# A change to a kernel

A Trainium2 kernel in raw Bass. Each change is traced through the code before it is run; then its result is given, and at the end why.

## The inputs

From the reference program:

~~~python
kernel_name = 'mk_decoder_preln_d2_seqx_r8_d2a8e2'
~~~

The reference program's inputs, by name, type and shape:

~~~text
x: float32 [16, 128, 128]
ctx_512: float32 [16, 120, 64]
L0_attn_W_in: float32 [128, 512]
L0_attn_W_delta: float32 [256, 256]
L0_attn_b_delta: float32 [256]
L0_attn_W_B: float32 [256, 16]
L0_attn_W_C: float32 [256, 16]
L0_attn_A_log: float32 [256, 16]
L0_attn_D_param: float32 [256]
L0_attn_W_out: float32 [256, 128]
L0_xattn_Wq: float32 [128, 128]
L0_xattn_bq: float32 [128]
L0_xattn_Wk: float32 [64, 128]
L0_xattn_bk: float32 [128]
L0_xattn_Wv: float32 [64, 128]
L0_xattn_bv: float32 [128]
L0_ffn_w_router: float32 [128, 8]
L0_ffn_w1: float32 [8, 128, 256]
L0_ffn_w3: float32 [8, 128, 256]
L0_ffn_w2: float32 [8, 256, 128]
L0_ffn_sw1: float32 [128, 256]
L0_ffn_sw3: float32 [128, 256]
L0_ffn_sw2: float32 [256, 128]
L1_attn_omega: float32 [1, 1, 256]
L1_attn_Win: float32 [512, 128]
L1_attn_Wl: float32 [256, 256]
L1_attn_bl: float32 [256]
L1_attn_Wv: float32 [256, 256]
L1_attn_bv: float32 [256]
L1_attn_Wout: float32 [128, 256]
L1_xattn_Wq: float32 [128, 128]
L1_xattn_bq: float32 [128]
L1_xattn_Wk: float32 [64, 128]
L1_xattn_bk: float32 [128]
L1_xattn_Wv: float32 [64, 128]
L1_xattn_bv: float32 [128]
L1_xattn_Wo: float32 [128, 128]
L1_xattn_bo: float32 [128]
L1_ffn_gate_wi: float32 [128, 512]
L1_ffn_gate_bi: float32 [512]
L1_ffn_gate_wo: float32 [512, 128]
L1_ffn_gate_bo: float32 [128]
L1_ffn_exp_wi: float32 [8, 128, 512]
L1_ffn_exp_bi: float32 [8, 512]
L1_ffn_exp_wo: float32 [8, 512, 128]
L1_ffn_exp_bo: float32 [8, 128]
~~~

## The kernel

This version passes the check below. Parts that the changes do not touch are left out, as marked.

~~~python
import numpy as np
import concourse.bass as bass
from concourse import mybir
from contextlib import ExitStack
F32 = mybir.dt.float32
BF16 = mybir.dt.bfloat16
F32R = mybir.dt.float32r
ALU = mybir.AluOpType
ACT = mybir.ActivationFunctionType
AX = mybir.AxisListType
P = 128
B, T, D = 16, 128, 128
N = B * T
GB = 4
NG = B // GB
GT = GB * T
DI = 256
HI = DI // P
NS = 16
LK, DC = 120, 64
E = 8
H0 = 256
M0 = H0 // P
# ... lines 24 to 33 left out
NC = T // C4
KG = GB * NC
SPAN = 8
NSPAN = NC // SPAN
DRIVE = 4
# ... lines 39 to 44 stand in the diff
        def sb(name, shape, dt=F32):
            return ctx.enter_context(nc.sbuf_tensor(name, shape, dt))
        def sem(name):
            return ctx.enter_context(nc.semaphore(name))
        ps = ctx.enter_context(nc.psum_tensor("ps", [P, 8, GT], F32))
        X = sb("X", [P, B, D])
# ... lines 51 to 63 left out
        negA = sb("negA", [P, HI, NS])
# ... lines 65 to 69 left out
        coef = sb("coef", [P, 4, HI])
# ... lines 71 to 74 left out
        for name, shape in (
            ("W_in", [P, 4, P]), ("W_delta", [P, HI, DI]), ("b_delta", [P, HI]), ("W_BC", [P, HI, 2 * NS]),
            ("A_log", [P, HI, NS]), ("D_param", [P, HI]), ("W_out", [P, HI, D]),
            ("Wq0", [P, P]), ("bq0", [P, 1]), ("Wk0", [DC + 1, P]), ("Wv0", [DC + 1, P]), ("ctxT", [DC + 1, B, LK]),
            ("router0", [P, E]),
            ("omega", [P, HI]), ("Win1", [P, 4, P]), ("Wl", [P, HI, DI]), ("bl", [P, HI]), ("Wv", [P, HI, DI]),
            ("bv", [P, HI]), ("Wout1", [P, HI, D]),
            ("Wq1", [P, P]), ("bq1", [P, 1]), ("Wk1", [DC + 1, P]), ("Wv1", [DC + 1, P]), ("Wo1", [P, P]),
            ("bo1", [1, P]),
            ("gate_wi", [P, M1, P]), ("gate_bi", [P, M1]), ("gate_wo", [P, M1, D]), ("gate_bo", [1, D]),
# ... lines 85 to 87 left out
        ew0 = sb("ew0", [P, 2, 3, M0 * P])
        with nc.sbuf_tensor("R", [P, 4, 2, 2 * GT], F32) as R:
            pass
        sb("over_R0", [P, 2, 2 * GT])
        xhl = sb("xhl", [P, 2, N], F32R)
        whl = sb("whl", [P, 2, 2, GT], F32R)
        with nc.sbuf_tensor("G", [P, 6, HI, N], F32) as G:
# ... lines 95 to 97 left out
        kz = sb("kz", [P, 2, 2, HQ * LK], F32R)
        ew1 = R[:, 0, :, :].rearrange("p s (w n) -> p s w n", w=2)
        S = {}
        for name in (
            "x_in0", "x_in1", "x_in2", "x_in3", "w_win", "w_mamba", "w_ctx", "w_lru", "w_att", "w_gate", "w_e0a", "w_e0b", "w_e1a", "w_e1b", "out_sent",
            "const", "const_rest", "dve_step", "act_step", "pool_step",
            "ln_stats", "ln_scale", "ln_xn_a", "ln_xn_b", "ln_tr", "ln_xnT", "ln_lo", "w_upper", "w_split",
            "in_mm", "in_silu", "dl_mm", "delta", "column0", "du", "bc_mm", "bc_split",
            "diag_ready", "b_bcast", "c_bcast", "decay", "b_copied", "drive", "scanned", "hc", "hc_pool", "c_copied", "y_acc", "y_gated", "a_out", "a_res",
            "q_mm", "q_ev", "k_mm", "k_ev", "v_mm", "v_ev", "sc_mm", "sc_max", "sc_exp", "pt_mm", "pt_ev", "pv_mm", "pv_res",
# ... lines 108 to 115 left out
            "up1_mm", "act1", "hid1", "down1", "res1", "coef_done", "coef_sp", "omega_sp",
# ... lines 117 to 121 left out
            def __call__(self, ins):
                self.n += 1
                ins.then_inc(self.s, 1)
                self.eng.wait_ge(self.s, self.n)
        block = ctx.enter_context(nc.Block())
# ... lines 127 to 132 stand in the diff
            else:
                eng.wait_ge(S["hc"], n_dve(i))
        SPLIT = (0, 2, 3, 5)
        PARTS = ((0, 0), (0, 1), (1, 0))
        ln_bank = lambda i, g: g + 4 * (i in (2, 5))
        wslot = lambda n: (n + 1) % 2
        N_E0, N_WIN1, N_GATE, N_E1 = 1, E + 2, E + 3, E + 4
        gcols = lambda g: slice(g * GT, (g + 1) * GT)
        gb = lambda g: slice(g * GB, (g + 1) * GB)
# ... lines 142 to 156 stand in the diff
        hidr = G[:, 4, :, :].rearrange("p h (s n) -> p (h s) n", n=2 * GT)
        pair = G[:, 5, 0, :].rearrange("p (k b e f) -> p k b e f", k=2, b=B, e=E)
        gl = G[:, 3, 0, :].rearrange("p (b d) -> p b d", b=B)
        top = G[:, 3, 1, 0:B * 8].rearrange("p (b k) -> p b k", b=B)
        cwT = G[0:E, 5, 1, :].rearrange("p (b t) -> p b t", b=B)
        xi, z1, lam, vv, nb, ww = (GBUF(i) for i in range(6))
# ... lines 163 to 188 left out
        def y_out(g, h):
            if h == 0:
                return r0[:, gcols(g)]
            return (R[:, 2, 0, :] if g < 2 else R[:, 3, 1, :])[:, g % 2 * GT:(g % 2 + 1) * GT]
# ... lines 193 to 199 left out
        khl = R[:, 2:4, :, :].rearrange("p i s n -> p i (s n)")[:, :, 0:B * LK].rearrange("p i (b k) -> p i b k", b=B)
        v1S = G[:, 1, 0, :].rearrange("p (b d) -> p b d", b=B)
        p1 = G[:, 2, 0, 0:NH * LK].rearrange("p (h k) -> p h k", h=NH)
        e1 = G[:, 2, 1, 0:NH * LK].rearrange("p (h k) -> p h k", h=NH)
        eT = G[:, 3, :, :].rearrange("p s (h q) -> p s h q", h=NH)
        vz = G[:, 4, 0, 0:2 * HQ * P].rearrange("p (s j c) -> p s j c", s=2, j=HQ)
        oT = G[:, 4, 1, 0:P]
        bo_b = G[:, 4, 1, P:2 * P]
        rsum = G[:, 4, 1, 2 * P:3 * P]
        omask = G[:, 4, 1, 3 * P:4 * P].rearrange("p (j m) -> p j m", j=HQ)
        def bank(i, n=1):
            return ps[:, i:i + n, :]
        by_position = lambda ap: ap.rearrange("p (b c i) -> p i c b", b=GB, i=C4)
        @block.sync
        def _(sp):
            for g in range(NG):
                sp.dma_start(X[:, gb(g), :], a["x"].rearrange("b t d -> t b d")[:, gb(g), :]).then_inc(S[f"x_in{g}"], 16)
# ... lines 217 to 226 left out
            load("w_ctx", (("ctxT", a["ctxT"]), ("Wq0", a["Wq0"]), ("bq0", a["bq0"]), ("Wk0", a["Wk0"]),
# ... lines 228 to 235 left out
            def expert0(slot, s, w1, w3, w2):
                sp.dma_start(ew0[:, slot, 0, :], w1).then_inc(S[s], 16)
                sp.dma_start(ew0[:, slot, 1, :], w3).then_inc(S[s], 16)
                sp.dma_start(ew0[:, slot, 2, :].rearrange("p (m n) -> p m n", m=M0), half(w2)).then_inc(S[s], 16)
# ... lines 240 to 255 left out
            for g in range(NG):
                sp.wait_ge(S["res1"], NG * (E - 1) + g + 1)
                sp.dma_start(out.rearrange("b t d -> t b d")[:, gb(g), :], X[:, gb(g), :]).then_inc(S["out_sent"], 16)
            sp.wait_ge(S["out_sent"], 16 * NG)
        @block.gpsimd
        def _(pool):
            step = Chain(pool, S["pool_step"])
            gp = nc.gpsimd
            def ln_scale(i, groups=range(NG)):
                for g in groups:
                    pool.wait_ge(S["ln_stats"], i * NG + g + 1)
                    step(gp.tensor_tensor(rstd[:, gb(g)], small[:, 0, gb(g)], mhalf[:, gb(g)], ALU.pow))
                    gp.tensor_tensor(shift[:, gb(g)], nmean[:, gb(g)], rstd[:, gb(g)], ALU.mult).then_inc(S["ln_scale"], 1)
# ... lines 269 to 275 left out
            ln_scale(0)
# ... lines 277 to 292 left out
            def drive(i):
                if i % NS == 0:
                    pool.wait_ge(S["du"], i // NS + 1)
                pool.wait_ge(S["b_copied"], i + 1)
                if i >= 3:
                    pool.wait_ge(S["scanned"], i - 2)
                gp.tensor_tensor(halves(dBu[i % 3]), duT[:, :, gcols(i // NS)],
                                 Bsb[:, i % 4:i % 4 + 1, :].broadcast_to([P, HI, GT]), ALU.mult).then_inc(S["drive"], 1)
            def pool_hc(i):
                k = n_pool(i) - 1
                pool.wait_ge(S["scanned"], i + 1)
# ... lines 304 to 306 left out
                gp.tensor_tensor(halves(hC[i % 3]), halves(hst[i % 3]),
                                 Csb[:, k % 2:k % 2 + 1, :].broadcast_to([P, HI, GT]), ALU.mult).then_inc(S["hc_pool"], 1)
            for i in range(3):
                drive(i)
            for i in range(NG * NS):
                if i + 3 < NG * NS:
                    drive(i + 3)
# ... lines 314 to 320 stand in the diff
                    pool.wait_ge(S["up_mm"], M0 * NG * (e - 1))
# ... lines 322 to 327 stand in the diff
            pool.wait_ge(S["w_lru"], 16 * 6)
            pool.wait_ge(S["up_mm"], M0 * NG * E)
            split(N_WIN1, w["Win1"][:].rearrange("p m n -> p (m n)"))
            ln_scale(3)
            pool.wait_ge(S["xz_ev"], 1)
            for g in range(NG):
# ... lines 334 to 336 left out
                if g == 1:
                    pool.wait_ge(S["xz_ev"], 4 * NG)
                    gp.memset(cp[:, 0:GT], 0.0)
                elif g >= 2:
                    pool.wait_ge(S["dots_mm"], 2 * g - 2)
                pool.wait_ge(S["nb_done"], g + 1)
                N = pos(nb, g)
# ... lines 344 to 360 left out
            def drive_of(q):
# ... lines 362 to 364 left out
                step(gp.tensor_tensor(d, d, sk.unsqueeze(1).broadcast_to([P, HI, C4 * NG, GB * DRIVE]), ALU.mult))
# ... lines 366 to 382 left out
            ln_scale(4)
# ... lines 384 to 388 left out
            def keys(b):
                if b >= 2:
                    pool.wait_ge(S["hs_mm"], 2 * (b - 1))
                for i in range(2):
                    ins = gp.tensor_tensor(kz[:, b % 2, i, :].rearrange("p (j k) -> p j k", j=HQ),
                                           khl[:, i, b, :].unsqueeze(1).broadcast_to([P, HQ, LK]),
                                           hmask[:].unsqueeze(2).broadcast_to([P, HQ, LK]), ALU.mult)
                ins.then_inc(S["kz_ready"], 1)
            pool.wait_ge(S["hk_lo"], NG)
            keys(0)
# ... lines 399 to 401 left out
            gp.tensor_tensor(X[:], X[:], bo_b.unsqueeze(1).broadcast_to([P, B, D]), ALU.add).then_inc(S["bo_add"], 1)
            for b in range(B):
                if b + 1 < B:
                    keys(b + 1)
                if b >= 2:
                    pool.wait_ge(S["hv_sum"], b - 1)
                for j in range(HQ):
                    ins = gp.tensor_copy(vz[0:LK, b % 2, j].rearrange("p (r i d) -> p r i d", r=4, i=HQ)[:, :, j, :],
                                         v1S[0:LK, b, :].rearrange("p (r i d) -> p r i d", r=4, i=HQ)[:, :, j, :])
                ins.then_inc(S["vz_ready"], 1)
                if b % GB == GB - 2 and b > GB:
                    ln_scale(5, (b // GB - 1,))
            pool.wait_ge(S["w_gate"], 16 * 6)
            split(N_GATE, w["gate_wi"][:].rearrange("p m n -> p (m n)"))
            def split_e1(e):
# ... lines 417 to 419 left out
                elif e == 1:
                    pool.wait_ge(S["gu_mm"], M1 * NG)
                split(N_E1 + e, ew1[:, e % 2, 0])
            ln_scale(5, (NG - 1,))
# ... lines 424 to 426 left out
        def _(act):
            sc = nc.scalar
            step = Chain(act, S["act_step"])
            def normalize(i, g):
                act.wait_ge(S["ln_scale"], i * NG + g + 1)
                for b in range(g * GB, g * GB + GB // 2):
                    ins = sc.activation(xn[:, b, :], X[:, b, :], ACT.Identity, scale=rstd[:, b:b + 1], bias=shift[:, b:b + 1])
                ins.then_inc(S["ln_xn_a"], 1)
            def copy_xnT(i, g):
                act.wait_ge(S["ln_tr"], i * NG + g + 1)
                src = bank(ln_bank(i, g))[:, 0, :]
                if i == 2:
                    sc.copy(xnT[:, gcols(g)], src)
                if i == 3:
                    sc.copy(row(xhl[:, 0], g).rearrange("p i (c b) -> p i c b", b=GB), by_position(src)).then_inc(S["ln_xnT"], 1)
                else:
                    sc.copy((xhl[:, 0] if i in SPLIT else xnT)[:, gcols(g)], src).then_inc(S["ln_xnT"], 1)
            def layer_norm(i):
                for g in range(NG + 1):
                    if g < NG:
                        normalize(i, g)
                    if g:
                        copy_xnT(i, g - 1)
            for g in range(NG):
                normalize(0, g)
                if 1 <= g < NG - 1:
                    copy_xnT(0, g - 1)
                if g == 0:
                    act.wait_ge(S["w_win"], 16)
                    sc.copy(whl[:, wslot(0), 0], w["W_in"][:].rearrange("p m n -> p (m n)")).then_inc(S["w_upper"], 1)
            act.wait_ge(S["w_mamba"], 16 * 7)
            step(sc.activation(negA[:].rearrange("p h n -> p (h n)"), w["A_log"][:].rearrange("p h n -> p (h n)"), ACT.Exp))
            sc.mul(negA[:].rearrange("p h n -> p (h n)"), negA[:].rearrange("p h n -> p (h n)"), -1.0)
            for g in range(NG):
                if g >= 1 and g + 1 < NG:
                    copy_xnT(0, g + 1)
                for m in range(4):
                    act.wait_ge(S["in_mm"], 4 * g + m + 1)
                    dst = uT if m < HI else zT
                    sc.activation(dst[:, m % HI, gcols(g)], bank(4 + m)[:, 0, :], ACT.Silu).then_inc(S["in_silu"], 1)
            def b_copy(i):
# ... lines 468 to 470 left out
                sc.copy(Bsb[:, i % 4, :], bank(4)[:, 0, :]).then_inc(S["b_copied"], 1)
            def c_copy(i):
                k = n_pool(i) - 1
                act.wait_ge(S["c_bcast"], i + 1)
# ... lines 475 to 480 stand in the diff
                    act.wait_ge(S["dl_mm"], HI * g + m + 1)
                    sc.activation(dT[:, m, gcols(g)], bank(2 * (g % 2) + m)[:, 0, :], ACT.Softplus,
                                  bias=w["b_delta"][:, m:m + 1]).then_inc(S["delta"], 1)
                    if g == NG - 1:
                        b_copy(m)
            for g in range(NG):
                act.wait_ge(S["delta"], HI * (g + 1))
                for n in range(NS):
                    i, j = g * NS + n, n % 2
                    if i >= 2:
                        act.wait_ge(S["scanned"], i - 1)
                    else:
                        act.wait_ge(S["column0"], i + 1)
                    for m in range(HI):
                        sc.activation(
                            bank(2 * j + m)[:, 0, :].rearrange("p (b t) -> p b t", b=GB)[:, :, 1:T],
                            dT[:, m, gcols(g)].rearrange("p (b t) -> p b t", b=GB)[:, :, 1:T], ACT.Exp,
                            scale=negA[:, m, n:n + 1]).then_inc(S["decay"], 1)
                    if i + 2 < NG * NS:
# ... lines 500 to 505 stand in the diff
            def keys_and_values(i, k_copy, v_copy):
                for g in range(NG):
                    normalize(i, g)
                    k_copy(g)
                    if g:
                        copy_xnT(i, g - 1)
# ... lines 512 to 534 stand in the diff
                    act.wait_ge(S["up_mm"], k + 1)
# ... lines 536 to 545 stand in the diff
                    copy_xnT(2, NG - 2 + i)
                if i == 3:
                    act.wait_ge(S["rt_sub"], 1)
                    sc.activation(router[:, 1, :, :], router[:, 0, :, :], ACT.Exp).then_inc(S["rt_exp"], 1)
            for g in range(NG):
                normalize(3, g)
                if g == NG - 2:
                    for c in range(NG - 1):
                        copy_xnT(3, c)
            act.wait_ge(S["coef_done"], 1)
            def xz_copy(g):
                for m in range(4):
                    act.wait_ge(S["xz_mm"], 4 * g + m + 1)
                    sc.copy(row((xi if m < HI else z1)[:, m % HI], g), mix(bank(4 + m)[:, 0, :])).then_inc(S["xz_ev"], 1)
            def carry_last(g):
                act.wait_ge(S["w_done"], g + 1)
                sc.copy(pos(wc, g)[:, :, 3], pos(ww, g)[:, :, 3]).then_inc(S["w3_done"], 1)
            def e_copy(g):
                act.wait_ge(S["dots_mm"], 2 * g + 2)
                sc.copy(row(cp, g)[:, 1:C4], e_psum(g).rearrange("p (i k) -> p i k", k=KG)).then_inc(S["e_ev"], 1)
            xz_copy(0)
            copy_xnT(3, NG - 1)
            xz_copy(1)
            for g in range(NG):
                for m in range(HI):
                    act.wait_ge(S["l_mm"], HI * g + m + 1)
                    sc.activation(row(lam[:, m], g), mix(bank(m)[:, 0, :]), ACT.Sigmoid, bias=w["bl"][:, m:m + 1])\
                        .then_inc(S["l_ev"], 1)
                for m in range(HI):
                    act.wait_ge(S["v2_mm"], HI * g + m + 1)
                    sc.activation(row(vv[:, m], g), mix(bank(2 - 2 * m)[:, 0, :]), ACT.Identity, bias=w["bv"][:, m:m + 1])\
# ... lines 577 to 580 left out
                sc.activation(sq[:, g % 2], pos(vv, g), ACT.Square).then_inc(S["sq_done"], 1)
                for m in range(HI):
                    act.wait_ge(S["l_ev"], HI * g + m + 1)
                    sc.activation(row(lam[:, m], g), row(lam[:, m], g), ACT.Exp, scale=coef[:, 2, m:m + 1])\
# ... lines 585 to 592 left out
            for m in range(HI):
                sc.activation(z1[:, m, :], z1[:, m, :], ACT.Silu).then_inc(S["z_silu"], 1)
            def last_local(c):
                if c >= 2:
                    act.wait_ge(S["r_h"], c - 1)
                sc.copy(ws[:, c % 2, :, :, C4 + 1].rearrange("p h (g b) -> p h g b", b=GB), ends(gl3, c)).then_inc(S["g3_in"], 1)
            def h_copy(r, q):
                act.wait_ge(S["h_read" if q == 0 else "h_done"], r + 1)
                for i in (2 * q, 2 * q + 1):
                    ins = sc.copy(parts(vv)[:, :, i, :, span_cols(r)], h_span(i))
                ins.then_inc(S["h_ev"], 1)
            for m in range(HI):
                sc.mul(w["Wout1"][:, m, :], w["Wout1"][:, m, :], -1.0).then_inc(S["z_silu"], 1)
# ... lines 606 to 608 left out
            for c in range(NC):
# ... lines 610 to 614 left out
                sc.copy(s_sb.rearrange("p (q k) -> p q k", k=KG)[:, :, GB * c:GB * c + GB],
# ... lines 616 to 628 left out
            def v1_copy(g):
                act.wait_ge(S["hv_mm"], g + 1)
                sc.copy(v1S[0:LK, gb(g), :], bank(4 + g)[0:LK, 0, :].rearrange("p (b d) -> p b d", b=GB)).then_inc(S["hv_ev"], 1)
# ... lines 632 to 634 left out
            sc.copy(bo_b, bank(0)[:, 0, 0:P]).then_inc(S["bo_ev"], 1)
            for g in range(NG):
                act.wait_ge(S["hq_mm"], g + 1)
                sc.activation(qhl[:, 0, gcols(g)], bank(4 + g)[:, 0, :], ACT.Identity, bias=w["bq1"][:, 0:1]).then_inc(S["hq_ev"], 1)
            for b in range(B):
                for q in range(2):
# ... lines 641 to 645 left out
                    sc.activation(e1[:, hh, :], p1[:, hh, :], ACT.Exp, scale=float(DK) ** -0.5).then_inc(S["hs_exp"], 1)
                    if b >= 2:
                        act.wait_ge(S["hd_mm"], b - 1)
                    for r in (2 * q, 2 * q + 1):
                        act.wait_ge(S["ht_mm"], 4 * b + r + 1)
                        sc.copy(eT[0:LK, b % 2, HQ * r:HQ * r + HQ, :].rearrange("p h q -> p (h q)"),
                                bank(4 + r % 2)[0:LK, 0, :]).then_inc(S["ht_ev"], 1)
# ... lines 653 to 678 left out
        def _(dve):
            v = nc.vector
            step = Chain(dve, S["dve_step"])
            def ln_stats(i, g):
                bs = range(g * GB, (g + 1) * GB)
                for b in bs:
                    ins = v.bn_stats(stats[:, b, :], X[:, b, :])
                step(ins)
                for b in bs:
                    ins = v.bn_aggr(mv[:, b, :], stats[:, b, :])
                step(ins)
                v.tensor_scalar(nmean[:, gb(g)], mv[:, gb(g), 0], -1.0, None, ALU.mult)
                v.tensor_scalar(small[:, 0, gb(g)], mv[:, gb(g), 1], EPS, None, ALU.add).then_inc(S["ln_stats"], 1)
            def ln_norm(i, g):
                dve.wait_ge(S["ln_scale"], i * NG + g + 1)
                for b in range(g * GB + GB // 2, (g + 1) * GB):
                    ins = v.tensor_scalar(xn[:, b, :], X[:, b, :], mv[:, b, 0:1], rstd[:, b:b + 1], ALU.subtract, ALU.mult)
                ins.then_inc(S["ln_xn_b"], 1)
            def ln_lower(i, g):
                dve.wait_ge(S["ln_xnT"], i * NG + g + 1)
                src = bank(ln_bank(i, g))[:, 0, :]
                if i == 3:
                    lo, hi = (row(xhl[:, j], g).rearrange("p i (c b) -> p i c b", b=GB) for j in (1, 0))
                    v.tensor_tensor(lo, by_position(src), hi.bitcast(F32), ALU.subtract).then_inc(S["ln_lo"], 1)
                else:
                    v.tensor_tensor(xhl[:, 1, gcols(g)], src, xhl[:, 0, gcols(g)].bitcast(F32), ALU.subtract).then_inc(S["ln_lo"], 1)
            def layer_norm(i, complete, beside=lambda g: None):
                for g in range(NG + 2):
                    if g < NG:
                        complete(g)
                        ln_stats(i, g)
                    if 1 <= g <= NG:
                        ln_norm(i, g - 1)
                    if g >= 2 and i in SPLIT:
                        ln_lower(i, g - 2)
                    if g >= 2:
                        beside(g - 2)
# ... lines 716 to 723 left out
            def weigh(val, cw):
# ... lines 725 to 728 left out
                return v.tensor_tensor(cw, router[:, 4], small[:, 1, :].unsqueeze(2).broadcast_to([P, B, E]), ALU.mult)
# ... lines 730 to 735 left out
            for g in range(NG + 2):
                if g < NG:
                    x_ready(g)
                    ln_stats(0, g)
                if 1 <= g <= NG:
                    ln_norm(0, g - 1)
                if g == 2:
                    split_W_in()
                if g >= 2:
                    ln_lower(0, g - 2)
# ... lines 746 to 749 left out
            def bc_split(g):
                dve.wait_ge(S["bc_mm"], g + 1)
                psBC = bank(4 + g)[0:2 * NS, 0, :]
                rem = yT[0:2 * NS, 0, gcols(g)]
                mid = yT[0:2 * NS, 1, gcols(g)].bitcast(BF16)[:, 0:GT]
# ... lines 755 to 773 left out
            def scan(i):
# ... lines 775 to 779 left out
                v.tensor_tensor_scan(hst[i % 3], bank(2 * j, 2).rearrange("p h n -> p (h n)"), dBu[i % 3], 0.0,
                                     ALU.mult, ALU.add).then_inc(S["scanned"], 1)
            def gate_y(g):
                dve.wait_ge(S["y_acc"], (g + 1) * NS)
                v.tensor_tensor(yT[:, :, gcols(g)], bank(6, 2), zT[:, :, gcols(g)], ALU.mult).then_inc(S["y_gated"], 1)
            scan(0)
            for i in range(NG * NS):
                g, n = divmod(i, NS)
                if i + 1 < NG * NS:
                    scan(i + 1)
                if not on_pool(i):
                    dve.wait_ge(S["scanned"], i + 1)
                    dve.wait_ge(S["c_bcast"], i + 1)
                    if i >= 3:
# ... lines 794 to 803 stand in the diff
                    v.tensor_tensor(X[:, gb(g), :], X[:, gb(g), :], bank(g)[:, 0, :].rearrange("p (b d) -> p b d", b=GB),
# ... lines 805 to 820 stand in the diff
                dve.wait_ge(S["pv_mm"], g + 1)
                for b in range(GB):
                    bi = g * GB + b
# ... lines 824 to 837 stand in the diff
                step(v.tensor_reduce(small[:, 1, :], lg, AX.X, ALU.max))
                v.tensor_tensor(router[:, 0], lg, small[:, 1, :].unsqueeze(2).broadcast_to([P, B, E]), ALU.subtract)\
                    .then_inc(S["rt_sub"], 1)
                v.memset(pair[:, 0].rearrange("p b e f -> p b (e f)")[:, :, 0:E * E:E + 1], 0.0)
            def add_expert(i, cw, e, dn, rs):
                g = i % NG
                dve.wait_ge(S[dn], i + 1)
                for b in range(GB):
                    bi = g * GB + b
                    ins = v.scalar_tensor_tensor(X[:, bi, :], bank(4 + i % 2)[:, 0, b * D:(b + 1) * D], cw[:, bi, e:e + 1],
                                                 X[:, bi, :], ALU.mult, ALU.add)
                ins.then_inc(S[rs], 1)
            def hidden(i):
                if i >= 2:
                    dve.wait_ge(S["down0"], i - 1)
                for m in range(M0):
                    dve.wait_ge(S["silu0"], M0 * i + m + 1)
                    v.tensor_tensor(hidr[:, i % 2, m * GT:(m + 1) * GT], sh[:, i % 2, m * GT:(m + 1) * GT],
# ... lines 856 to 861 left out
            for i in range((E + 1) * NG + 1):
# ... lines 863 to 870 left out
                if i < 2:
                    ln_lower(2, NG - 2 + i)
                elif i == NG - 1:
                    subtract_top_logit()
                elif i == NG:
                    dve.wait_ge(S["rt_exp"], 1)
                    compare(probs, range(E // 2))
                elif i == NG + 1:
                    compare(probs, range(E // 2, E))
                    step(v.tensor_reduce(router[:, 2], pair[:, 0], AX.X, ALU.add))
                if i > E * NG:
                    g = i - 1 - E * NG
                    dve.wait_ge(S["res0"], i)
                    ln_stats(3, g)
                    if g:
                        ln_norm(3, g - 1)
            ln_norm(3, NG - 1)
            for g in range(NG):
                ln_lower(3, g)
# ... lines 890 to 1010 left out
            def k_lower(g):
                dve.wait_ge(S["hk_ev"], g + 1)
                v.tensor_tensor(khl[:, 1, gb(g), :].bitcast(F32R), bank(4 + g)[:, 0, 0:GB * LK].rearrange("p (b k) -> p b k", b=GB),
                                khl[:, 0, gb(g), :], ALU.subtract).then_inc(S["hk_lo"], 1)
# ... lines 1015 to 1019 left out
            def subtract_max(b, q):
# ... lines 1021 to 1027 left out
                v.tensor_tensor(p1[:, hh, :].rearrange("p (g j) k -> p g j k", j=HQ), sc2,
                                top8.unsqueeze(3).broadcast_to([P, 2, HQ, LK]), ALU.subtract).then_inc(S["hs_sub"], 1)
# ... lines 1030 to 1082 left out
            for e in range(1, E):
                ins = v.tensor_tensor(pair[:, 0, :, e, 0:e], le[:, :, 0:e], le[:, :, e:e + 1].broadcast_to([P, B, e]), ALU.is_equal)
            step(ins)
            step(v.tensor_reduce(router[:, 2], pair[:, 0], AX.X, ALU.add))
            for k in range(2):
                step(v.tensor_tensor(router[:, 3], top[:, :, k:k + 1].broadcast_to([P, B, E]), le, ALU.is_gt))
# ... lines 1089 to 1094 left out
            v.tensor_tensor(cw1[:], router[:, 4], small[:, 1, :].unsqueeze(2).broadcast_to([P, B, E]), ALU.mult).then_inc(S["gl_cw"], 1)
            dve.wait_ge(S["gl_cw"], 1)
            for i in range(E * NG + 1):
# ... lines 1098 to 1105 left out
                if 0 <= g < NG and turn == 0:
                    dve.wait_ge(S["wt_mm"], g + 1)
                    v.tensor_copy(cwT[:, gb(g), :], bank(6)[0:E, 0, :].rearrange("p (b t) -> p b t", b=GB)).then_inc(S["wt_ev"], 1)
                elif 0 <= g < NG:
                    dve.wait_ge(S["eb_mm"], g + 1)
                    dve.wait_ge(S["res1"], i)
                    v.tensor_tensor(X[:, gb(g), :], X[:, gb(g), :], bank(7)[:, 0, :].rearrange("p (b d) -> p b d", b=GB),
# ... lines 1113 to 1115 left out
        def _(pe):
            mm = nc.tensor.matmul
            def transpose_xn(i, g):
                for b in range(GB):
                    if b % (GB // 2) == 0:
                        pe.wait_ge(S["ln_xn_b" if b else "ln_xn_a"], i * NG + g + 1)
                    ins = nc.tensor.transpose(bank(ln_bank(i, g))[:, 0, b * T:(b + 1) * T], xn[:, g * GB + b, :], ident[:])
                ins.then_inc(S["ln_tr"], 1)
            def down(i, ks, lhs, rhs, o, width=D):
                for b in range(GB):
                    for k in range(ks):
                        ins = mm(bank(o)[:, 0, b * width:(b + 1) * width], lhs(k, b), rhs(k), start=k == 0, stop=k == ks - 1)
                return ins
            def up(out, n, m, g):
                for k, (i, j) in enumerate(PARTS):
                    rhs = row(xhl[:, j], g) if n == N_WIN1 else xhl[:, j, gcols(g)]
                    ins = mm(mix(out) if n == N_WIN1 else out, whl[:, wslot(n), i, m * P:(m + 1) * P], rhs, start=k == 0, stop=k == 2)
# ... lines 1133 to 1144 left out
            for g in range(NG):
                pe.wait_ge(S["in_silu"], 4 * (NG - 1) + g + 1)
                pe.wait_ge(S["in_silu"], 4 * g + HI)
                for k in range(HI):
                    ins = mm(bank(4 + g)[0:2 * NS, 0, :], w["W_BC"][:, k, :], uT[:, k, gcols(g)], start=k == 0, stop=k == HI - 1)
                ins.then_inc(S["bc_mm"], 1)
            def broadcast(bank_i, r, g, s):
                mm(bank(bank_i)[:, 0, :], sel[:, r, :], bc3[:, gcols(g)],
                   start=True, stop=True).then_inc(S[s], 1)
            def b_row(i):
# ... lines 1155 to 1166 stand in the diff
                    ins = mm(bank(6 + m)[:, 0, :], ident[:], hC[i % 3][:, m * GT:(m + 1) * GT], start=False,
                             stop=i % NS == NS - 1, skip_group_check=True)
                ins.then_inc(S["y_acc"], 1)
            for g in range(NG):
                for m in range(HI):
                    if g >= 2:
                        pe.wait_ge(S["delta"], HI * (g - 2) + m + 1)
                    for k in range(HI):
                        ins = mm(bank(2 * (g % 2) + m)[:, 0, :], w["W_delta"][:, k, m * P:(m + 1) * P], uT[:, k, gcols(g)],
                                 start=k == 0, stop=k == HI - 1)
                    ins.then_inc(S["dl_mm"], 1)
                if g == NG - 2:
                    pe.wait_ge(S["const_rest"], 1)
                    pe.wait_ge(S["bc_split"], NG)
# ... lines 1181 to 1189 stand in the diff
                    if g:
                        pe.wait_ge(S["y_gated"], g)
                    else:
                        pe.wait_ge(S["diag_ready"], HI)
                    for m in range(HI):
# ... lines 1195 to 1238 stand in the diff
                pe.wait_ge(S["ln_lo"], 2 * NG - 1)
# ... lines 1240 to 1246 stand in the diff
                    if g == 0:
                        pe.wait_ge(S["w_split"], N_E0 + e + 1)
                    if e == 0:
                        pe.wait_ge(S["ln_lo"], NG + g + 1)
# ... lines 1251 to 1259 stand in the diff
                if i == 2:
                    router_logits()
                if i >= 1:
                    c = i - 1
                    pe.wait_ge(S["hid0"], M0 * (c + 1))
# ... lines 1265 to 1267 left out
                    down(c, M0, lambda k, b: hidr[:, c % 2, k * GT + b * T:k * GT + (b + 1) * T],
                         lambda k: ew0[:, sl, 2, k * D:(k + 1) * D], 4 + c % 2).then_inc(S["down0"], 1)
# ... lines 1270 to 1281 left out
            def lam_or_v(g, wt, banks, done, freed):
                for m in range(HI):
                    if freed[m][1] > 0:
                        pe.wait_ge(S[freed[m][0]], freed[m][1])
                    for k in range(HI):
                        ins = mm(mix(bank(banks[m])[:, 0, :]), wt[:, k, m * P:(m + 1) * P], row(xi[:, k], g),
                                 start=k == 0, stop=k == HI - 1)
                    ins.then_inc(S[done], 1)
            def v_dot_v(g):
# ... lines 1291 to 1293 left out
                for i in range(C4):
                    for k in range(HI):
                        ins = mm(bank(3)[:, 0, i:i + 1], sq[:, g % 2, k, i], ones[:, 0:1], start=k == 0, stop=k == HI - 1)
                ins.then_inc(S["vt_mm"], 1)
            def spread_reciprocal(g):
                pe.wait_ge(S["rvv_done"], g + 1)
                for i in range(C4):
                    ins = mm(bank(3)[:, 0, i * KG:(i + 1) * KG], rvv[:, g, i:i + 1].broadcast_to([P, P]), ident[:], start=True, stop=True)
                ins.then_inc(S["vv_mm"], 1)
            def chunk_dots(g):
# ... lines 1304 to 1306 left out
                elif g:
# ... lines 1308 to 1312 left out
                for b, (first, n) in enumerate(((0, 3), (3, 2), (5, 1))):
                    pe.wait_ge(S["k_in"], 3 * g + b + 1)
                    for k in range(HI):
                        ins = mm(bank(dot_bank(g) + b)[:, 0, 0:n * KG], ones[:], kp[g % 2][:, k, first:first + n, :], start=k == 0, stop=k == HI - 1)
                ins.then_inc(S["dots_mm"], 1)
                pe.wait_ge(S["e_in"], g + 1)
                for k in range(HI):
                    ins = mm(e_psum(g), ones[:], ep[g % 2][:, k], start=k == 0, stop=k == HI - 1)
# ... lines 1321 to 1347 left out
            for c in range(NC):
                pe.wait_ge(S["r_sum"], c + 1)
                mm(slot(c), ones[:], us[:, c % 2], start=False, stop=True, skip_group_check=True).then_inc(S["s_mm"], 1)
# ... lines 1351 to 1370 left out
            for g in range(NG):
                pe.wait_ge(S["hv_ev"], g + 1)
                pe.wait_ge(S["ln_xnT"], 4 * NG + g + 1)
                mm(bank(4 + g)[:, 0, :], w["Wq1"][:], xnT[:, gcols(g)], start=True, stop=True).then_inc(S["hq_mm"], 1)
                if g == 0:
                    mm(bank(0)[:, 0, 0:P], ones[0:1, :], w["bo1"][:], start=True, stop=True).then_inc(S["bo_mm"], 1)
# ... lines 1377 to 1411 left out
            def head_out(b):
                pe.wait_ge(S["ho_ev"], b + 1)
                mm(bank(6 + b % 2)[:, 0, 2 * P:3 * P], oT, w["Wo1"][:], start=True, stop=True).then_inc(S["hw_mm"], 1)
# ... lines 1415 to 1460 left out
            for i in range(E * NG + 1):
# ... lines 1462 to 1471 left out
                if i >= 1:
# ... lines 1473 to 1479 left out
                    down(c, M1, lambda k, b: G[:, 2, c % 2, k * GT + b * T:k * GT + (b + 1) * T],
                         lambda k: ew1[:, sl, 1, k * D:(k + 1) * D], 4 + c % 2).then_inc(S["down1"], 1)
# ... lines 1482 to 1533 left out
~~~

## The check

Each version is built for the chip and then run in the instruction-level simulator with its race detector on. The run must end, and the outputs must be finite and agree with the reference within bounds. A version can fail by a data race, a semaphore race, a deadlock, NaN or inf, wrong values, a read of memory that it has not written, or a refusal by the build. The simulator fills memory that was never written with NaN and refuses most reads of bytes that still belong to an earlier tile. The race detector takes semaphore waits and drains, with what follows from them, as order. Queue order serves between TensorE's matmuls and transposes, except in the row-tile case below; on another engine it does not order a compute instruction's write after an earlier compute instruction's read, whatever the distance. It also counts as data races, when nothing orders them, two engines on one PSUM bank and 32-partition quadrant, reads included; two matmuls from different row tiles of one tiling mode into one bank and quadrant; and two Pool instructions in which different Q7 cores both read or both write the same 16 partitions, the cores being counted from each operand's start partition. A wait on an engine's compute instruction covers its earlier compute instructions. Most reads of SBUF or PSUM bytes last written under another tensor's name are refused, padding included.

## Change 1, to the kernel above

~~~diff
--- before.py
+++ after.py
@@ -39,6 +39,7 @@
 NDRIVE = NC // DRIVE
 FIRST_ROUND = (10, 18, 26)
 POOL_HC = (1, 4, 7, 10, 13)
+KV_STATE = (3, 6, 9, 12)
 EB = 8
 def decoder_program(nc, a, out):
     with ExitStack() as ctx:
@@ -127,6 +128,9 @@
         on_pool = lambda i: i % NS in POOL_HC
         n_pool = lambda i: sum(on_pool(k) for k in range(i + 1))
         n_dve = lambda i: i + 1 - n_pool(i)
+        makes_kv = lambda i: i // NS in (1, 2) and i % NS in KV_STATE
+        kv_of = lambda i: NG * (i // NS - 1) + KV_STATE.index(i % NS)
+        c_bank = lambda i: 4 if i == NG * NS - 1 else 5
         def wait_hc(eng, i):
             if on_pool(i):
                 eng.wait_ge(S["hc_pool"], n_pool(i))
@@ -142,15 +146,14 @@
         GBUF = lambda i: G[:, i, :, :]
         uT, zT, dT, duT = (GBUF(i) for i in range(4))
         yT = GBUF(4)
-        tmpT = GBUF(5)
         dBu = [R[:, 0, 0, :], R[:, 0, 1, :], LN[:, 0, 0:2 * GT]]
         hst = [R[:, 1, 0, :], R[:, 1, 1, :], LN[:, 0, 2 * GT:4 * GT]]
         hC = [R[:, 2, 0, :], R[:, 2, 1, :], LN[:, 1, 0:2 * GT]]
         Csb = LN[:, 1, 2 * GT:4 * GT].rearrange("p (i n) -> p i n", n=GT)
         Bsb = R[:, 3, :, :].rearrange("p s (i n) -> p (s i) n", n=GT)
         qT = G[:, 0, 0, :]
-        kT = G[:, 0, 1, 0:B * LK].rearrange("p (b k) -> p b k", b=B)
-        vS = G[:, 1, 0, :].rearrange("p (b d) -> p b d", b=B)
+        kT = G[:, 5, 0, 0:B * LK].rearrange("p (b k) -> p b k", b=B)
+        vS = G[:, 5, 1, :].rearrange("p (b d) -> p b d", b=B)
         pr = G[:, 1, 1, 0:B * LK].rearrange("p (b k) -> p b k", b=B)
         prT = G[:, 2, 0, :].rearrange("p (b q) -> p b q", b=B)
         sh = G[:, 3, :, :].rearrange("p h (s n) -> p (h s) n", n=2 * GT)
@@ -314,7 +317,6 @@
                 if on_pool(i):
                     pool_hc(i)
             step(gp.memset(nones[:], -1.0))
-            ln_scale(1)
             def split_e0(e):
                 pool.wait_ge(S["w_e0b" if e % 2 else "w_e0a"], 48 * (e // 2 + 1))
                 if e >= 2:
@@ -322,6 +324,7 @@
                 split(N_E0 + e, ew0[:, e % 2, 0:2].rearrange("p w n -> p (w n)"))
             split_e0(0)
             split_e0(1)
+            ln_scale(1)
             ln_scale(2)
             for e in range(2, E + 1):
                 split_e0(e)
@@ -475,6 +478,12 @@
                 if k >= 2:
                     act.wait_ge(S["hc_pool"], k - 1)
                 sc.copy(Csb[:, k % 2, :], bank(5)[:, 0, :]).then_inc(S["c_copied"], 1)
+            def k0_copy(g):
+                act.wait_ge(S["k_mm"], g + 1)
+                sc.copy(kT[:, gb(g), :], bank(4)[:, 0, 0:GB * LK].rearrange("p (b k) -> p b k", b=GB)).then_inc(S["k_ev"], 1)
+            def v0_copy(g):
+                act.wait_ge(S["v_mm"], g + 1)
+                sc.copy(vS[0:LK, gb(g), :], bank(4)[0:LK, 0, :].rearrange("p (b d) -> p b d", b=GB)).then_inc(S["v_ev"], 1)
             sc.activation(coef[:, 1, :], w["omega"][:], ACT.Softplus).then_inc(S["omega_sp"], 1)
             for g in range(NG):
                 for m in range(HI):
@@ -500,6 +509,10 @@
                         b_copy(i + 2)
                     if i >= 2 and on_pool(i - 2):
                         c_copy(i - 2)
+                    if makes_kv(i) and kv_of(i) < NG:
+                        k0_copy(kv_of(i))
+                    elif makes_kv(i):
+                        v0_copy(kv_of(i) - NG)
             for i in range(NG * NS - 2, NG * NS):
                 if on_pool(i):
                     c_copy(i)
@@ -512,23 +525,44 @@
                         v_copy(g - 1)
                 copy_xnT(i, NG - 1)
                 v_copy(NG - 1)
-            def k0_copy(g):
-                act.wait_ge(S["k_mm"], g + 1)
-                sc.copy(kT[:, gb(g), :], bank(4 + g)[:, 0, 0:GB * LK].rearrange("p (b k) -> p b k", b=GB)).then_inc(S["k_ev"], 1)
-            def v0_copy(g):
-                act.wait_ge(S["v_mm"], g + 1)
-                sc.copy(vS[0:LK, gb(g), :], bank(4 + g)[0:LK, 0, :].rearrange("p (b d) -> p b d", b=GB)).then_inc(S["v_ev"], 1)
-            act.wait_ge(S["y_gated"], NG)
-            keys_and_values(1, k0_copy, v0_copy)
-            for g in range(NG):
+            def queries(g):
                 act.wait_ge(S["q_mm"], g + 1)
                 sc.activation(qT[:, gcols(g)], bank(4 + g)[:, 0, :], ACT.Identity, bias=w["bq0"][:, 0:1]).then_inc(S["q_ev"], 1)
-            for g in range(NG):
+            def exponentials(g):
                 act.wait_ge(S["sc_max"], g + 1)
                 for b in range(GB):
                     sc.activation(pr[:, g * GB + b, :], bank(g)[:, 0, b * LK:(b + 1) * LK], ACT.Exp,
                                   bias=small[:, 1, g * GB + b:g * GB + b + 1],
                                   accum_out=small[:, 2, g * GB + b:g * GB + b + 1]).then_inc(S["sc_exp"], 1)
+            def probabilities(g):
+                act.wait_ge(S["pt_mm"], g + 1)
+                sc.copy(prT[0:LK, gb(g), :], bank(4 + g)[0:LK, 0, :].rearrange("p (b q) -> p b q", b=GB)).then_inc(S["pt_ev"], 1)
+            normalize(1, 0)
+            copy_xnT(1, 0)
+            queries(0)
+            normalize(1, 1)
+            copy_xnT(1, 1)
+            queries(1)
+            exponentials(0)
+            normalize(1, 2)
+            probabilities(0)
+            copy_xnT(1, 2)
+            queries(2)
+            normalize(1, 3)
+            copy_xnT(1, 3)
+            exponentials(1)
+            queries(3)
+            probabilities(1)
+            exponentials(2)
+            normalize(2, 0)
+            probabilities(2)
+            exponentials(3)
+            copy_xnT(2, 0)
+            normalize(2, 1)
+            probabilities(3)
+            copy_xnT(2, 1)
+            normalize(2, 2)
+            normalize(2, 3)
             def silu_up(i):
                 for m in range(M0):
                     k = M0 * i + m
@@ -536,10 +570,6 @@
                     if i >= 2:
                         act.wait_ge(S["hid0"], k + 1 - 2 * M0)
                     sc.activation(sh[:, i % 2, m * GT:(m + 1) * GT], bank(m)[:, 0, :], ACT.Silu).then_inc(S["silu0"], 1)
-            for g in range(NG):
-                normalize(2, g)
-                if 1 <= g < NG - 1:
-                    copy_xnT(2, g - 1)
             for i in range((E + 1) * NG):
                 silu_up(i)
                 if i < 2:
@@ -794,10 +824,9 @@
                         dve.wait_ge(S["y_acc"], i - 2)
                     v.tensor_tensor(hC[i % 3].rearrange("p (h n) -> p h n", h=HI),
                                     hst[i % 3].rearrange("p (h n) -> p h n", h=HI),
-                                    bank(5).broadcast_to([P, HI, GT]), ALU.mult).then_inc(S["hc"], 1)
+                                    bank(c_bank(i)).broadcast_to([P, HI, GT]), ALU.mult).then_inc(S["hc"], 1)
                 if n == 1 and g:
                     gate_y(g - 1)
-            gate_y(NG - 1)
             def add_out(done, res):
                 def complete(g):
                     dve.wait_ge(S[done], g + 1)
@@ -805,16 +834,14 @@
                                     ALU.add).then_inc(S[res], 1)
                     dve.wait_ge(S[res], g + 1)
                 return complete
-            layer_norm(1, add_out("a_out", "a_res"))
-            dve.wait_ge(S["omega_sp"], 1)
-            v.tensor_scalar(coef[:, 2, :], coef[:, 1, :], -8.0, None, ALU.mult).then_inc(S["coef_done"], 1)
-            for g in range(NG):
+            def score_max(g):
                 dve.wait_ge(S["sc_mm"], g + 1)
                 v.tensor_reduce(small[:, 1, gb(g)], bank(g)[:, 0, 0:GB * LK].rearrange("p (b k) -> p b k", b=GB), AX.X,
                                 ALU.max, negate=True).then_inc(S["sc_max"], 1)
-            for g in range(NG):
-                dve.wait_ge(S["pt_mm"], g + 1)
-                v.tensor_copy(prT[0:LK, gb(g), :], bank(4 + g)[0:LK, 0, :].rearrange("p (b q) -> p b q", b=GB)).then_inc(S["pt_ev"], 1)
+            add_gated_y = add_out("a_out", "a_res")
+            def first_half(g):
+                add_gated_y(g)
+                ln_stats(1, g)
             def add_attended(g):
                 dve.wait_ge(S["sc_exp"], GB * (g + 1))
                 step(v.reciprocal(small[:, 3, gb(g)], small[:, 2, gb(g)]))
@@ -824,14 +851,34 @@
                     v.scalar_tensor_tensor(X[:, bi, :], bank(g)[:, 0, b * D:(b + 1) * D], small[:, 3, bi:bi + 1], X[:, bi, :],
                                            ALU.mult, ALU.add).then_inc(S["pv_res"], 1)
                 dve.wait_ge(S["pv_res"], GB * (g + 1))
-            for g in range(NG):
+            def second_half(g):
                 add_attended(g)
                 ln_stats(2, g)
-                if g >= 1:
-                    ln_norm(2, g - 1)
-                if g >= 2:
-                    ln_lower(2, g - 2)
-            ln_norm(2, NG - 1)
+            first_half(0)
+            gate_y(NG - 1)
+            ln_norm(1, 0)
+            first_half(1)
+            first_half(2)
+            ln_norm(1, 1)
+            score_max(0)
+            first_half(3)
+            ln_norm(1, 2)
+            ln_norm(1, 3)
+            score_max(1)
+            second_half(0)
+            score_max(2)
+            second_half(1)
+            score_max(3)
+            ln_norm(2, 0)
+            second_half(2)
+            ln_norm(2, 1)
+            ln_lower(2, 0)
+            second_half(3)
+            ln_norm(2, 2)
+            ln_lower(2, 1)
+            ln_norm(2, 3)
+            dve.wait_ge(S["omega_sp"], 1)
+            v.tensor_scalar(coef[:, 2, :], coef[:, 1, :], -8.0, None, ALU.mult).then_inc(S["coef_done"], 1)
             def subtract_top_logit():
                 dve.wait_ge(S["rt_mm"], 1)
                 lg = bank(6)[:, 0, 0:B * E].rearrange("p (b e) -> p b e", b=B)
@@ -1155,12 +1202,23 @@
                 if i:
                     pe.wait_ge(S["b_copied"], i)
                 broadcast(4, i % NS, i // NS, "b_bcast")
+            def keys(g, copied):
+                pe.wait_ge(S["b_copied"], copied)
+                mm(bank(4)[:, 0, 0:GB * LK], w["Wk0"][:], w["ctxT"][:, gb(g), :].rearrange("p b k -> p (b k)"),
+                   start=True, stop=True).then_inc(S["k_mm"], 1)
+            def values(g, copied):
+                pe.wait_ge(S["b_copied"], copied)
+                for b in range(GB):
+                    ins = mm(bank(4)[0:LK, 0, b * D:(b + 1) * D], w["ctxT"][:, g * GB + b, :], w["Wv0"][:], start=True, stop=True)
+                ins.then_inc(S["v_mm"], 1)
             def c_row(i):
-                if i and on_pool(i - 1):
+                if i == NG * NS - 1:
+                    pe.wait_ge(S["b_copied"], NG * NS)
+                elif i and on_pool(i - 1):
                     pe.wait_ge(S["c_copied"], n_pool(i - 1))
                 elif i:
                     pe.wait_ge(S["hc"], n_dve(i - 1))
-                broadcast(5, i % NS + NS, i // NS, "c_bcast")
+                broadcast(c_bank(i), i % NS + NS, i // NS, "c_bcast")
             def y_sum(i):
                 wait_hc(pe, i)
                 for m in range(HI):
@@ -1181,9 +1239,14 @@
                     b_row(0)
             b_row(1)
             b_row(2)
+            pe.wait_ge(S["w_ctx"], 16 * 6)
             for i in range(NG * NS):
                 g, n = divmod(i, NS)
-                if i + 3 < NG * NS:
+                if makes_kv(i) and kv_of(i) < NG:
+                    keys(kv_of(i), i + 3)
+                elif makes_kv(i):
+                    values(kv_of(i) - NG, i + 3)
+                elif i + 3 < NG * NS:
                     b_row(i + 3)
                 c_row(i)
                 if n == 2:
@@ -1195,44 +1258,64 @@
                         mm(bank(6 + m)[:, 0, :], diagD[:, m, :], uT[:, m, gcols(g)], start=True, stop=False, skip_group_check=True)
                 if i >= 2:
                     y_sum(i - 2)
-            y_sum(NG * NS - 2)
-            y_sum(NG * NS - 1)
-            for g in range(NG):
-                pe.wait_ge(S["y_gated"], NG)
+                if makes_kv(i):
+                    if kv_of(i) < NG:
+                        pe.wait_ge(S["k_ev"], kv_of(i) + 1)
+                    else:
+                        pe.wait_ge(S["v_ev"], kv_of(i) - NG + 1)
+                    b_row(i + 3)
+            def out_projection(g):
+                pe.wait_ge(S["y_gated"], g + 1)
+                if g < 2:
+                    pe.wait_ge(S["scanned"], NG * NS - 1)
                 down(g, HI, lambda k, b: yT[:, k, (g * GB + b) * T:(g * GB + b + 1) * T], lambda k: w["W_out"][:, k, :], g)\
                     .then_inc(S["a_out"], 1)
-            pe.wait_ge(S["w_ctx"], 16 * 6)
-            for g in range(NG):
-                mm(bank(4 + g)[:, 0, 0:GB * LK], w["Wk0"][:], w["ctxT"][:, gb(g), :].rearrange("p b k -> p (b k)"),
-                   start=True, stop=True).then_inc(S["k_mm"], 1)
-            for g in range(NG):
-                transpose_xn(1, g)
-                pe.wait_ge(S["k_ev"], g + 1)
-                for b in range(GB):
-                    ins = mm(bank(4 + g)[0:LK, 0, b * D:(b + 1) * D], w["ctxT"][:, g * GB + b, :], w["Wv0"][:], start=True, stop=True)
-                ins.then_inc(S["v_mm"], 1)
-            for g in range(NG):
-                pe.wait_ge(S["v_ev"], g + 1)
+            def queries(g):
                 pe.wait_ge(S["ln_xnT"], NG + g + 1)
                 mm(bank(4 + g)[:, 0, :], w["Wq0"][:], xnT[:, gcols(g)], start=True, stop=True).then_inc(S["q_mm"], 1)
-            for g in range(NG):
+            def scores(g):
                 pe.wait_ge(S["q_ev"], g + 1)
                 for b in range(GB):
                     bi = g * GB + b
                     ins = mm(bank(g)[:, 0, b * LK:(b + 1) * LK], qT[:, bi * T:(bi + 1) * T], kT[:, bi, :], start=True, stop=True)
                 ins.then_inc(S["sc_mm"], 1)
-            for g in range(NG):
+            def probabilities(g):
                 pe.wait_ge(S["sc_exp"], GB * (g + 1))
-                pe.wait_ge(S["v_ev"], g + 1)
                 for b in range(GB):
                     ins = nc.tensor.transpose(bank(4 + g)[0:LK, 0, b * T:(b + 1) * T], pr[:, g * GB + b, :], ident[:])
                 ins.then_inc(S["pt_mm"], 1)
-            for g in range(NG):
+            def attend(g):
                 pe.wait_ge(S["pt_ev"], g + 1)
                 for b in range(GB):
                     ins = mm(bank(g)[:, 0, b * D:(b + 1) * D], prT[0:LK, g * GB + b, :], vS[0:LK, g * GB + b, :], start=True, stop=True)
                 ins.then_inc(S["pv_mm"], 1)
+            out_projection(0)
+            y_sum(NG * NS - 2)
+            y_sum(NG * NS - 1)
+            out_projection(1)
+            transpose_xn(1, 0)
+            out_projection(2)
+            queries(0)
+            out_projection(3)
+            scores(0)
+            transpose_xn(1, 1)
+            queries(1)
+            scores(1)
+            probabilities(0)
+            transpose_xn(1, 2)
+            queries(2)
+            attend(0)
+            scores(2)
+            transpose_xn(1, 3)
+            queries(3)
+            scores(3)
+            probabilities(1)
+            attend(1)
+            probabilities(2)
+            attend(2)
             transpose_xn(2, 0)
+            probabilities(3)
+            attend(3)
             transpose_xn(2, 1)
             def router_logits():
                 pe.wait_ge(S["ln_xnT"], 3 * NG)
@@ -1240,7 +1323,6 @@
                 for b in range(B):
                     ins = mm(bank(6)[:, 0, b * E:(b + 1) * E], xnT[:, b * T:(b + 1) * T], w["router0"][:], start=True, stop=True)
                 ins.then_inc(S["rt_mm"], 1)
-            pe.wait_ge(S["pv_res"], B)
             for i in range((E + 1) * NG + 1):
                 e, g = divmod(i, NG)
                 if i < (E + 1) * NG:
@@ -1251,9 +1333,13 @@
                     for m in range(M0):
                         if i:
                             pe.wait_ge(S["silu0"], M0 * (i - 1) + m + 1)
+                        else:
+                            pe.wait_ge(S["pv_res"], GB * (m + 1))
                         up(bank(m)[:, 0, :], N_E0 + e, m, g)
                         if i:
                             pe.wait_ge(S["hid0"], M0 * (i - 1) + m + 1)
+                        else:
+                            pe.wait_ge(S["pv_res"], GB * (M0 + m + 1))
                         up(bank(2 + m)[:, 0, :], N_E0 + e, M0 + m, g).then_inc(S["up_mm"], 1)
                 if i < 2:
                     transpose_xn(2, NG - 2 + i)
~~~

### Trace

1. Hunks in order.
- Constants: `KV_STATE`.
- Helpers: `makes_kv`, `kv_of`, and `c_bank`, which puts the last C row in bank 4.
- Views: `tmpT` is removed. `kT` moves to G[:,5,0] and `vS` to G[:,5,1].
- Pool: `ln_scale(1)` moves behind `split_e0(0)` and `split_e0(1)`.
- ACT: `k0_copy` and `v0_copy` read bank 4 inside the scan loop. The attention is interleaved by group, and `pt_ev` now comes from ACT. The wait on `y_gated` NG is gone.
- DVE: `bank(c_bank(i))`; `gate_y(NG - 1)` follows `first_half(0)`; the halves are interleaved; the coef lines move down.
- PE: `keys` and `values` in bank 4 delay `b_row`. `out_projection(0)` precedes the last two `y_sum`. The first `up` waits on `pv_res` per bank.

2. Which iterations make keys and values? i = 19, 22, 25, 28 give kv 0..3, and 35, 38, 41, 44 give 4..7. At i=19 PE runs `keys(0, 22)`. B rows 0..21 have been issued, and b_copied 22 means row 21 has left bank 4. ACT makes that copy at its own i=19 (`b_copy(i + 2)`), then `c_copy(17)`, then `k0_copy(0)`. PE goes on with c_row(19) and y_sum(17), waits `k_ev` 1, and issues `b_row(22)`. Bank 4 is therefore handed row 21, keys, row 22, with a wait at each handover.

3. Can that block? y_sum(17) needs pool_hc(17), which needs c_copy(17); ACT issues that copy before `k0_copy`. c_row(19) needs hc(18), with c_bcast 19 issued at PE i=18 and drive(18) long issued. Pool at i=19 waits in drive(22) for b_copied 23, which comes once `k_ev` has arrived. None of ACT's decay, b_copy(21) or c_copy(17) needs row 22. The last trip, i=44, is `values(3, 47)`: rows 0..46 are issued, b_copy(46) is at ACT i=44, then `v_ev` 4 and b_row(47). It does not block.

4. c_row(63) writes bank 4 after `b_copied` 64, so row 63 (issued at i=60) has been read. It no longer waits for hc(62), but that one reads bank 5. 63 % 16 = 15 is not in POOL_HC, so DVE alone reads it, through `bank(c_bank(i))`. `c_copy` keeps bank 5 and never handles 63.

5. Are the weights there? `pe.wait_ge(S["w_ctx"], 16 * 6)` stands before the loop. The load is early in SP's list; any waits in the omitted SP lines are not visible. ACT's `bq0` read follows from `q_mm`.

6. Is G[:,5] free during the scan? The printed scan lines use G0..G4 (uT, zT, dT, duT, yT). `bc_split` takes its scratch from yT in the printed part; lines 755 to 773 are left out, as is any use of `tmpT`. `pair` (G[:,5,0]) is first written after `rt_mm`, which PE issues after every `scores` read of kT. `cwT` in G[:,5,1] comes much later than `attend`.

7. Does early splitting hit live bytes? R has 8192 words per partition. `over_R0` takes 2048, `xhl` 4096 and `whl` 2048, so whl seems to lie on R[:,3], which is `Bsb`. `split_e0(0)` would then overwrite Bsb without `ln_scale(1)` in front. Bsb's writer is ACT, and drive(63) waited for `b_copied` 64. Its readers are Pool drives, and a Pool write after a Pool read needs a wait. `step(gp.memset(nones[:], -1.0))` waits on Pool's own later instruction and so covers drive(63). PE's old reads of whl for W_in lie before the scan chain. In `ln_scale(1)` itself nothing else is lost.

8. LN overlays: dBu[2], hst[2], hC[2] and Csb lie in LN. The definitions of xn and xnT are left out, so they are taken as LN[:,0] and LN[:,1]. normalize(1,0) follows ln_stats(1,0), which DVE issues after scan(63), so dBu[2] (read by scan 62) and hst[2] (read by hc 62) are finished. copy_xnT(1,0) follows `transpose_xn(1, 0)`, which PE places after y_sum(62), the last reader of hC[2]. Csb's last reader, pool_hc(61), was awaited in y_sum(61). Losing ACT's `y_gated` wait costs nothing here.

9. G reuse. `queries(0)` writes uT's bytes after `q_mm`, behind all PE uses. `exponentials(0)` writes pr over zT[:,1]. gate_y(3) reads zT, and DVE issues it before `score_max(0)`, so `sc_max` 1 covers it. prT lies on dT and ACT is now its writer. ACT's own decay reads are covered through decay, scanned, hc, y_sum and `pt_mm`.

10. Banks 0 to 3. `out_projection(0)` and (1) wait scanned 63, so scan(62), user of banks 0 and 1, is over; scan(63) uses 2 and 3. Projections 2 and 3 follow y_sum(63), hence hc(63) and scanned 64. Bank 0 then passes first_half(0) DVE, transpose (after `ln_xn_a` 5, and from b=2 `ln_xn_b` 5), copy_xnT, scores (q_ev 1), score_max, exponentials, attend (pt_ev 1, which ACT issues after exponentials(0)) and add_attended. The first `up` waits pv_res 4 for bank 0, 12 for bank 2, 8 for bank 1 and 16 for bank 3: exact.

11. Banks 4 to 7. queries(0) takes bank 4 after hc(63). queries(2) and (3) take 6 and 7 after `y_gated` 4, awaited in out_projection(3). probabilities(g) follows sc_exp 4(g+1). For g=3 ACT issues queries(3) before exponentials(3), and g=0, 1, 2 are alike. transpose_xn(2,0) in bank 4 follows normalize(2,0), after probabilities(0). For (2,1), normalize(2,1) follows probabilities(1).

12. Deadlock over the three new lists.
- first_half(0) needs only out_projection(0), which needs scanned 63. gate_y(3) needs y_sum(63).
- PE transpose(1,1) needs ln_norm(1,1), after first_half(2), which needs out_projection(2), issued earlier.
- exponentials(0) needs score_max(0), issued after ln_norm(1,1), with scores(0) already issued.
- PE queries(2) needs copy_xnT(1,2), behind ACT probabilities(0), and pt_mm 1 is earlier on PE.
- scores(3) needs queries(3), behind exponentials(1), which needs score_max(1).
- probabilities(2) needs exponentials(2), so score_max(2), so second_half(0), so attend(0).
- transpose(2,0) needs ln_norm(2,0), after score_max(3) and second_half(1), so attend(1).
- probabilities(3) needs exponentials(3), issued before copy_xnT(2,0).
- attend(3) needs ACT probabilities(3), behind normalize(2,1), whose statistics come from second_half(1).
- transpose(2,1) needs ln_norm(2,1), before second_half(3).

Pool takes ln_scale(1) g=0..3, then (2), in DVE's order of statistics. Every wait has an earlier producer.

13. Statistics reuse: ln_stats(2,0) rewrites stats, mv, nmean and small[:,0], read by Pool, ACT and DVE in layer 1. `pv_mm` 1 follows all of those readers through transpose(1,0), queries, scores and attend. X[gb(0)] is covered the same way. small[:,1] is rewritten only after `rt_mm`, behind ln_xnT 12, which ACT issues after its exponentials.

14. Counting semaphores: ln_xnT, ln_tr, ln_xn_a, ln_xn_b, ln_scale and ln_lo keep layer and group order on each engine. `pt_ev` has one incrementer. `coef_done` is raised later but is awaited only after layer 3's normalizations. On `w_split`, Pool's first increment follows Pool's own scan loop, so PE's early wait cannot meet it.

15. Legality: the Trainium skill's page "PSUM — Partial Sum Buffer" lets ScalarE read PSUM and keeps a matmul within one bank. The keys use 480 fp32 columns and the values 512, so both fit. A `first_mm` in bank 4 clears bits only there, leaving the sums in banks 6 and 7 intact.

16. Weighing: no fault is found. The riskiest new access is `split_e0(0)` over the probable Bsb bytes, closed by the `step` on the `nones` memset. Next is bank 4 shared by B rows and keys, closed by the `b_copied` and `k_ev` waits. What remains open is hidden use of G[:,5] or `tmpT`. The forecast is a pass.

Verdict before the run: it passes the check (chance of passing: 84 in 100).

### Result

The version passed the check. It also gave the right result on a Trainium2 chip.

## Why change 1 passed

A near version deadlocked:

~~~text
DeadlockException: Deadlock detected!
simulate(): machine quiescent with 15 timeline(s) still parked — deadlock:
  Core 0: PE waits for ACT, ACT waits for PE.
  Core 0: PE is stuck at I-6093 (Matmult, kernel.py:1199): c_copied (Sem146) is 7 and must be >= 8. ACT I-1234 (TensorCopy, kernel.py:480) would add 1, but comes 3 instructions after I-1230, where ACT is stuck; 12 more instructions would add to it.
  Core 0: ACT is stuck at I-1230 (EventSemaphore, just before kernel.py:474): b_bcast (Sem138) is 27 and must be >= 28. PE I-6099 (Matmult, kernel.py:1199) would add 1, but comes 4 instructions after I-6093, where PE is stuck; 36 more instructions would add to it.
[cut]
~~~

From that version to this one:

~~~diff
--- before.py
+++ after.py
@@ -40,5 +40,5 @@
 FIRST_ROUND = (10, 18, 26)
 POOL_HC = (1, 4, 7, 10, 13)
-KV_FIRST = 20
+KV_STATE = (3, 6, 9, 12)
 EB = 8
 def decoder_program(nc, a, out):
@@ -129,6 +129,6 @@
         n_pool = lambda i: sum(on_pool(k) for k in range(i + 1))
         n_dve = lambda i: i + 1 - n_pool(i)
-        makes_kv = lambda i: KV_FIRST <= i < KV_FIRST + 4 * NG and i % 2 == 0
-        kv_of = lambda i: (i - KV_FIRST) // 2
+        makes_kv = lambda i: i // NS in (1, 2) and i % NS in KV_STATE
+        kv_of = lambda i: NG * (i // NS - 1) + KV_STATE.index(i % NS)
         c_bank = lambda i: 4 if i == NG * NS - 1 else 5
         def wait_hc(eng, i):
~~~

The easiest break is in the scan loop: in a keys-or-values iteration PE postpones `b_row(i + 3)` until after `c_row(i)`. On ACT, an iteration issues `b_copy(i + 2)` before `c_copy(i - 2)`. If state i - 1 is on Pool, `c_row(i)` waits for its `c_copied`. That copy stands behind a `b_copy` of the very row PE has postponed.

The near version did this at i = 24. State 23 is 23 % 16 = 7, in `POOL_HC`, and is the eighth Pool state, so `c_row(24)` needs `c_copied` 8. ACT's i = 25 first runs `b_copy(27)`, needing `b_bcast` 28, and `b_row(27)` follows `c_row(24)`. The message shows exactly 7 against 8 and 27 against 28.

`KV_STATE = (3, 6, 9, 12)` prevents it: the preceding states 2, 5, 8, 11 are all outside `POOL_HC = (1, 4, 7, 10, 13)`. So `c_row(i)` takes the branch `pe.wait_ge(S["hc"], n_dve(i - 1))`. States i - 2 are on Pool, but `y_sum(i - 2)` only needs ACT's iteration i, whose `b_copy(i + 2)` uses a row already issued.

The rule, that each engine issues in order and so waits must not form a cycle, comes from the code and the message.

The trace in hindsight. The forecast was right. Step 3 decided it. It traced i = 19 and saw that `c_row(19)` needs hc(18), a DVE state. For i = 44 it followed only the B rows and ended "It does not block" without the C wait. State 43 is 43 % 16 = 11, not on Pool, so the conclusion stands, but `KV_STATE` was never compared with `POOL_HC` in general. Steps 5, 6 and 8 rested partly on left-out lines, and step 7 on a probable layout. The pass shows that in the simulator no left-out use of G[:,5] or of `tmpT` broke the build or raised a race, and that the early `split_e0(0)` is ordered there. The chip run shows a right result.

To carry over. When a change postpones one engine's production inside a loop, check for every chosen iteration that no wait passed before the postponed instruction needs work queued on another engine behind its consumer; here, compare i - 1 with the Pool states, not just the first trip.
